# A change to a kernel

A Trainium2 kernel in raw Bass. Each change is traced through the code before it is run; then its result is given, and at the end why.

## The inputs

From the reference program:

~~~python
kernel_name = 'mk_cond_resid_d1_seqx_r2_6301cc'
_drawn_inputs = setup_inputs
def setup_inputs(seed: int=0):
    np.random.seed(seed)
    _w = jnp.asarray
    def _rec_inputs():
        import jax
        import jax.numpy as jnp
        _rk = jax.random.key(seed)
        x = -0.0002928 + 1 * jax.random.normal(jax.random.fold_in(_rk, 1), (8, 512, 512), jnp.float32)
        _lenS = 512 - jax.random.randint(jax.random.fold_in(_rk, 7), (8,), 0, max(1, 512 // 4) + 1, jnp.int32)
        _lenS2 = 512 - jax.random.randint(jax.random.fold_in(_rk, 8), (8,), 0, max(1, 512 // 4) + 1, jnp.int32)
        cond_1024 = 0.0061147 + 1.02565 * jax.random.normal(jax.random.fold_in(_rk, 11), (8, 512), jnp.float32)
        return (x, cond_1024)
    x, cond_1024 = _rec_inputs()
    def _L0_cond_setup():
        import jax, jax.numpy as jnp
        import numpy as np
        D_MODEL = 512
        NUM_HEADS = 16
        HEAD_DIM = D_MODEL // NUM_HEADS
        def _split_heads(t):
            B, S, _ = t.shape
            return t.reshape(B, S, NUM_HEADS, HEAD_DIM).transpose(0, 2, 1, 3)
        key = jax.random.key(seed)
        ks = jax.random.split(key, 8)
        B, S = (4, 512)
        scale = 1.0 / np.sqrt(D_MODEL)
        return {'x': jax.random.normal(ks[0], (B, S, D_MODEL), jnp.float32), 'tokens': jax.random.normal(ks[1], (B, 1, D_MODEL), jnp.float32), 'Wq': jax.random.normal(ks[2], (D_MODEL, D_MODEL), jnp.float32) * scale, 'bq': jnp.zeros((D_MODEL,), jnp.float32), 'Wk': jax.random.normal(ks[3], (D_MODEL, D_MODEL), jnp.float32) * scale, 'bk': jnp.zeros((D_MODEL,), jnp.float32), 'Wv': jax.random.normal(ks[4], (D_MODEL, D_MODEL), jnp.float32) * scale, 'bv': jnp.zeros((D_MODEL,), jnp.float32)}
    _L0_cond_all = _L0_cond_setup()
    _L0_cond_in = {k: v for k, v in _L0_cond_all.items() if k in ('Wq', 'bq', 'Wk', 'bk', 'Wv', 'bv')}
    del _L0_cond_all
    return {'x': x, 'cond_1024': cond_1024, 'L0_cond_Wq': _L0_cond_in['Wq'], 'L0_cond_bq': _L0_cond_in['bq'], 'L0_cond_Wk': _L0_cond_in['Wk'], 'L0_cond_bk': _L0_cond_in['bk'], 'L0_cond_Wv': _L0_cond_in['Wv'], 'L0_cond_bv': _L0_cond_in['bv']}
def setup_inputs(seed=0):
    import zlib
    import numpy as np
    out = dict(_drawn_inputs(seed))
    spreads = {'L0_cond_bq': (0.0, 0.38), 'L0_cond_bk': (0.0, 0.8), 'L0_cond_bv': (0.0, 0.1)}
    factors = {}
    for name, (base, spread) in spreads.items():
        noise = np.random.default_rng([zlib.crc32(name.encode()), seed]).standard_normal(out[name].shape)
        drawn = base * np.exp(spread * noise) if base else spread * noise
        out[name] = jnp.asarray(drawn.astype(out[name].dtype))
    for name, factor in factors.items():
        out[name] = (out[name] * factor).astype(out[name].dtype)
    return out
~~~

## The kernel

This version passes the check below. Parts that the changes do not touch are left out, as marked.

~~~python
from contextlib import ExitStack
import concourse.bass as bass
from concourse import mybir
F32 = mybir.dt.float32
F32R = mybir.dt.float32r
ALU = mybir.AluOpType
ACT = mybir.ActivationFunctionType
AXX = mybir.AxisListType.X
P = 128
B, S, D = 8, 512, 512
H, HD = 16, 32
KC = D // P
G = B * KC
NSLOT = 3
NB = 2
SLOTS = 16
SCALE = float(HD) ** -0.5
FIN = 4
WARM, WARM_MORE, V_AHEAD, MORE_AT = 4, 2, 7, 22
MAX_LEAD = 9
FIRST_PROJ = (1, 2, 3, 3, 3, 3, 3, 2, 2, 2, 2, 2, 2, 2, 2, 2)
PROJ = (1, 1, 3, 3, 3, 3, 3, 3, 3, 3, 3, 2, 2, 1, 1, 1)
VALUES_AT, TOTALS_BEHIND = 1, 1
TURN_AT = 9
V_AT, X_AT, Q_HI_AT, K_HI_AT = 4, 5, 10, 16
Q_LO_AT, K_LO_AT = 11, 17
FINISH_AT = (1, 1, 1, 1)
SUMS_AT = (4, 6)
END_MAXIMA = ((1, 1, 1, 1, 1, 1, 1, 1, 1, 2, 2, 2, 2, 2, 2, 2), (1, 1, 0, 1, 1, 0, 1, 1, 0, 1, 1, 0, 1, 1, 0, 1),
              (1, 0, 1, 1, 0, 1, 1, 0, 0, 0, 0, 0, 0, 0, 0, 0))
END_PROJ = ((0, 1, 3, 3, 3, 3, 3, 3, 2, 1, 1, 1, 2, 2, 2, 2), (1, 1, 1, 1, 0, 0, 0, 0, 0, 0, 0, 0, 0, 0, 0, 0))
END_Q_HI_AT, END_Q_LO_AT, END_K_HI_AT, END_K_LO_AT, END_V_AT = 6, 7, 10, 11, 4
END_VALUES_AT = ((), (8, 14), (9, 13), (4, 9))
END_SUMS_AT = 12
POOL_ADDS = 2
END_KEY_SUMS_AT = (5, 9)
END_BANKS = ((1, 8, 3), (2, 11, 4))
LAST_EARLY = (0, 1)
LAST_ORDER = (0, 2, 3)
ADD_FIRST = 0
def cond_attention(nc, xT, condT, wqT, wkT, wvT, biasT, outT):
    with ExitStack() as ctx:
        def sb(name, shape, dt=F32):
            return ctx.enter_context(nc.sbuf_tensor(name, shape, dt))
        def sem(name):
            return ctx.enter_context(nc.semaphore(name))
        Qs = sb("Qs", [P, NSLOT, 4, S], F32R)
        Ks = sb("Ks", [P, NSLOT, 4, S], F32R)
        Pt = sb("Pt", [P, KC, 4, S])
        A = sb("A", [P, 4, S])
        room = nc.sbuf_base
        sb("weights", [P, 6, KC, D])
        after = room + 4 * 4 * KC * D
# ... lines 54 to 60 left out
        Xh = sb("Xh", [P, 2, KC, S], F32R)
        Xl = sb("Xl", [P, 2, KC, S], F32R)
        V = sb("V", [P, 2, KC, D])
# ... lines 64 to 80 left out
        bank = [ctx.enter_context(nc.psum_tensor(f"bank{i}", [P, 512], F32)) for i in range(8)]
        MXB = bank[0:2]
        STB = bank[2:4]
        OB = bank[4:6]
        RB = bank[6:8]
        d_c = sem("d_c")
        d_b = sem("d_b")
        d_w = [[sem(f"d_w{i}{kc}") for kc in range(KC)] for i in range(3)]
        d_x0 = [sem(f"d_x0{kc}") for kc in range(KC)]
        d_x = [sem(f"d_x{i}") for i in range(2)]
        d_st = [[sem(f"d_st{i}{qk}") for qk in range(2)] for i in range(NSLOT)]
        d_mr = [sem(f"d_mr{i}") for i in range(2)]
        d_ks = sem("d_ks")
        d_res = sem("d_res")
# ... lines 95 to 116 left out
        v_mx = sem("v_mx")
        v_mt = sem("v_mt")
        v_s = sem("v_s")
        v_f = sem("v_f")
# ... lines 121 to 125 left out
        t_pj = sem("t_pj")
        t_vj = sem("t_vj")
        t_mx = sem("t_mx")
        t_st = sem("t_st")
# ... lines 130 to 135 left out
        RANGES = ((0, 1), (1, 2), (2, 4))
        turns = {}
        def ring_bank(use):
            return RB[turns[use] % NB]
        def freed(use):
            kind, g = use
            return {"q": (v_lo, 2 * g + 1), "k": (v_lo, 2 * g + 2), "v": (a_v, g + 1)}[kind]
        def v_bank():
            return ring_bank(("v", G - 1))
        def k_bank():
            return ring_bank(("k", G - 1))
# ... lines 147 to 156 left out
        def st_bank(u):
            return (STB + [v_bank(), MXB[1]])[st_bank_of[u]] if u >= SLOTS * (G - 3) else STB[st_bank_of[u]]
        def o_bank(g):
            return {G - 3: k_bank(), G - 2: OB[1], G - 1: OB[0]}[g] if g >= G - 3 else OB[g % 2]
        def sums_bank(g):
            return MXB[0] if g == G - 2 else o_bank(G - 3)
        def hi_part(qk, g):
            return A[:, qk, :].bitcast(F32R) if g == 1 else hi[:, qk, :]
        def lo_part(qk, g):
            return A[:, 2 + qk, :].bitcast(F32R) if g == 1 else lo[:, qk, :]
        def parts_before(g):
            return {0: None, 1: None, 2: 0}.get(g, g - 1)
        def stacked(qk, g):
            return (Xh, Xl)[qk][:, 0, :, :] if g == G - 1 else (Qs, Ks)[qk][:, g % NSLOT, :, :]
        def exponentials(g):
            return Pt2 if g in (G - 3, G - 1) else Pt
        def added_up(g):
            return {G - 4: V[:, 0, :, :], G - 3: A2[:, :, :], G - 1: V[:, 0, :, :]}.get(g, A[:, :, :])
        def res_rows(g):
            i = g - (G - 4)
            return (hi, lo)[i // 2][:, i % 2, :].bitcast(F32) if i >= 0 else res[:, :]
        def out_rows(g):
            return ends[:, g - (G - 4), :] if g >= G - 4 else ot[:, :]
        def st_unit(g, kc, j):
            return SLOTS * g + 4 * kc + j + 1
        def finished(g, i):
            return FIN * g + i
        def due(t, n, at, ahead, first=0):
            g = t - at // SLOTS + ahead
            return g if n == at % SLOTS and first <= g < G else None
        def tensor_program(e):
            order = []
            def take(use):
                turns[use] = len(order)
                order.append(use)
                if len(order) > NB:
                    e.wait_ge(*freed(order[-1 - NB]))
                return ring_bank(use)
            def x_wait(b, kc):
                if b == 0:
                    e.wait_ge(v_x, kc + 1)
                else:
                    e.wait_ge(p_x, KC * (b - 1) + kc + 1)
            def project_qk(qk, g, n):
# ... lines 201 to 214 left out
                if n == 11:
                    m.then_inc(t_pj, 1)
            def weights_wait(qk, c, i):
                if i == 0:
                    e.wait_ge(a_w, 2 * c + qk + 1)
                elif i == 2 and c < 2:
                    e.wait_ge(v_w, 2 * c + qk + 1)
                elif i == 2:
                    e.wait_ge(p_w, KC + 2 * (c - 2) + qk + 1)
            def warm_up():
                e.wait_ge(v_c, 2)
                for i in range(WARM):
                    e.matmul(MXB[0][:, 0:256], res[:, 0:P], res[:, 0:256], start=True, stop=True)
            def warm_up_more():
                for i in range(WARM_MORE):
                    e.matmul(MXB[0][:, 0:64], res[:, 0:P], res[:, 0:64], start=True, stop=True)
# ... lines 231 to 253 left out
            def project_v(g, n):
# ... lines 255 to 266 left out
                if n == 11:
                    m.then_inc(t_vj, 1)
            def project(kind, g, n):
                if kind == "v":
                    project_v(g, n)
                else:
                    project_qk("qk".index(kind), g, n)
            def maxima(u, total=None):
                g, m = divmod(u, SLOTS)
                qc, j = divmod(m, 4)
                sl = g % NSLOT
                q, k = stacked(0, g), stacked(1, g)
                if u >= 2:
                    e.wait_ge(v_mx, u - 1)
                if total is not None:
                    e.wait_ge(v_f, finished(total, 1))
                if m == 0:
                    e.wait_ge(d_st[sl][0], 16 * 3 * (g // NSLOT + 1))
                    e.wait_ge(d_st[sl][1], 16 * 3 * (g // NSLOT + 1))
                e.matmul(MXB[u % 2][:, :], q[0:96, j, qc * P:(qc + 1) * P], k[0:96, j, :],
                         start=True, stop=True).then_inc(t_mx, 1)
            def scores(g, n):
                kc, j = divmod(n, 4)
                q, k = stacked(0, g), stacked(1, g)
                if n == 0:
                    e.wait_ge(d_mr[g % 2], 64 * (g // 2 + 1))
                    if g < NSLOT:
                        e.wait_ge(p_ks, g + 1)
                    if g == G - 1:
                        e.wait_ge(d_ks, 16)
                u = SLOTS * g + n
                if st_bank_before[u] >= 0:
                    e.wait_ge(a_e, st_bank_before[u] + 1)
                elif u < 2:
                    e.wait_ge(a_tc, 5 + u)
                elif st_bank_of[u] == 2:
                    e.wait_ge(a_v, G)
                else:
                    e.wait_ge(v_mx, SLOTS * G)
                e.matmul(st_bank(u)[:, :], k[0:98, j, kc * P:(kc + 1) * P], q[0:98, j, :],
                         start=True, stop=True).then_inc(t_st, 1)
            def values(g, chunks):
                b, c = divmod(g, KC)
                if 0 in chunks:
                    if g == G - 3:
                        e.wait_ge(v_ml, 1)
                    elif g >= G - 2:
                        e.wait_ge(v_f, finished(g - 3, FIN))
                    elif g >= 2:
                        e.wait_ge(v_f, finished(g - 2, FIN))
                if g == 0:
                    e.wait_ge(v_tb, 6)
                for kc in chunks:
                    if c == 0:
                        e.wait_ge(a_v, KC * b + kc + 1)
                    e.wait_ge(a_e, st_unit(g, kc, 3))
                    for j in range(4):
                        h = 4 * c + j
                        m = e.matmul(o_bank(g)[32 * j:32 * j + 32, :], V[:, b % 2, kc, h * HD:(h + 1) * HD],
                                     exponentials(g)[:, kc, j, :], start=(kc == 0), stop=(kc == KC - 1))
                    m.then_inc(t_pv, 1)
            def totals(g, bk):
                e.wait_ge(v_s, 2 * (g + 1))
                for j in range(4):
                    m = e.matmul(bk[32 * j:32 * j + 32, 0:16], sel[:, :], part_sums[:, g % 2, j, :],
                                 start=True, stop=True)
                m.then_inc(t_l, 1)
            def end_totals(g):
                e.wait_ge(v_mx, SLOTS * G)
                e.wait_ge(v_f, finished(g - 1, 1))
                totals(g, MXB[0])
            def last_sums(g, parts):
                for kc in parts:
                    if kc == 0:
                        if g == G - 1:
                            e.wait_ge(v_f, finished(G - 3, FIN))
                            e.wait_ge(v_a, 1)
                        else:
                            e.wait_ge(v_f, finished(G - 3, 1))
                            e.wait_ge(p_a, 3 * g + POOL_ADDS)
                    else:
                        e.wait_ge(a_e, st_unit(g, kc, 3))
                    for j in range(4):
                        m = e.matmul(sums_bank(g)[32 * j:32 * j + 32, :], ones[:, :],
                                     added_up(g)[:, j, :] if kc == 0 else exponentials(g)[:, kc, j, :],
                                     start=(kc == 0), stop=(kc == KC - 1))
                if KC - 1 in parts:
                    m.then_inc(t_l, 1)
# ... lines 355 to 381 left out
            done = V_AHEAD
            for u in range(SLOTS + MAX_LEAD):
                maxima(u)
                if u in (2, 3):
                    condition_sum(u - 2, 2)
                more = 2 if u < MORE_AT else 3
                for k, g, n in first[done:done + more]:
                    project(k, g, n)
                done += more
            for k, g, n in first[done:]:
                project(k, g, n)
            for t in range(G - 4):
                work = [(k, t + 3, n) for k in "vqk" for n in range(12)]
                done = 0
                for n in range(SLOTS):
                    scores(t, n)
                    u = SLOTS * (t + 1) + n + MAX_LEAD
                    maxima(u, t - 2 if n == VALUES_AT + 1 and t >= 2 else None)
                    count = (PROJ if t else FIRST_PROJ)[n]
                    for k, g, i in work[done:done + count]:
                        project(k, g, i)
                    done += count
                    if n == VALUES_AT and t >= 1:
                        values(t - 1, range(TOTALS_BEHIND))
                        if t >= 2:
                            e.wait_ge(v_mx, u)
                            totals(t - 2, MXB[(u + 1) % 2])
                        values(t - 1, range(TOTALS_BEHIND, KC))
            u = SLOTS * (G - 3) + MAX_LEAD
            work = [(k, G - 1, n) for k in "qkv" for n in range(12)]
            done = 0
            for i in range(4):
                t = G - 4 + i
                for n in range(SLOTS):
                    scores(t, n)
                    count = END_MAXIMA[i][n] if i < 3 else 0
                    todo = work[done:done + END_PROJ[i][n] if i < 2 else 0]
                    done += len(todo)
                    for m in range(count):
                        maxima(u, t - 2 if i == 0 and n == VALUES_AT + 1 and m == 0 else None)
                        u += 1
                        if m < count - 1:
                            for k, g, p in todo[:1]:
                                project(k, g, p)
                            todo = todo[1:]
                    for k, g, p in todo:
                        project(k, g, p)
                    if i == 0 and n == VALUES_AT:
                        values(t - 1, range(TOTALS_BEHIND))
                        e.wait_ge(v_mx, u - 1)
                        totals(t - 2, MXB[u % 2])
                        values(t - 1, range(TOTALS_BEHIND, KC))
                    elif i == 1 and n in END_VALUES_AT[i]:
                        values(t - 1, (0, 1) if n == END_VALUES_AT[i][0] else (2, 3))
                    elif i < 2:
                        pass
                    elif n == END_VALUES_AT[i][0]:
                        values(t - 1, (0,))
                        end_totals(t - 3)
                        values(t - 1, (1, 2, 3) if len(END_VALUES_AT[i]) == 1 else (1,))
                    elif n in END_VALUES_AT[i]:
                        values(t - 1, (2, 3))
                    if i == 3 and n == END_SUMS_AT:
                        end_totals(G - 3)
                        values(G - 1, LAST_EARLY)
                        last_sums(G - 2, (0,) + tuple(range(POOL_ADDS + 1, KC)))
            last_sums(G - 1, LAST_ORDER)
            values(G - 1, tuple(range(len(LAST_EARLY), KC)))
        def scalar_program(e):
            def w_hi(qk, c):
                e.wait_ge(d_w[qk][c], 16)
                e.activation(Wh[:, qk, c, :], wraw[qk][:, c, :], ACT.Copy).then_inc(a_w, 1)
            def wv_hi(kc):
                e.wait_ge(d_w[2][kc], 16)
                e.activation(Wvh[:, kc, :], wraw[2][:, kc, :], ACT.Copy).then_inc(a_wv, 1)
            def x0_hi(kc):
                e.wait_ge(d_x0[kc], 16)
                e.activation(Xh[:, 0, kc, :], xraw[:, kc, :], ACT.Copy).then_inc(a_x, 1)
            def x_hi(b, kc):
                n = KC * (b - 1) + kc
                e.wait_ge(d_x[n % 2], 16 * (n // 2 + 1))
                if b >= 2 and kc == 0:
                    e.wait_ge(t_pj, 2 * KC * (b - 1))
                    e.wait_ge(t_vj, KC * (b - 1))
                e.activation(Xh[:, b % 2, kc, :], xr[:, n % 2, :], ACT.Copy).then_inc(a_x, 1)
            def copy_part(qk, i):
                c0, c1 = RANGES[i]
                e.wait_ge(t_tc, 2 * i + qk + 1)
                e.activation(part[qk][:, c0 * P:c1 * P], STB[qk][:, c0 * P:c1 * P], ACT.Copy).then_inc(a_tc, 1)
            def qk_hi(qk, g):
                b, c = divmod(g, KC)
                e.wait_ge(t_pj, 2 * g + qk + 1)
                if b == 0:
                    e.wait_ge(v_tb, 2 * min(c, 2) + qk + 1)
                if (before := parts_before(g)) is not None:
                    e.wait_ge(d_st[before % NSLOT][qk], 16 * 3 * (before // NSLOT + 1))
                e.activation(hi_part(qk, g), ring_bank(("qk"[qk], g))[:, :], ACT.Identity,
                             bias=tb[:, qk, c, b:b + 1]).then_inc(a_hi, 1)
            def v_copy(g):
                b, c = divmod(g, KC)
                e.wait_ge(t_vj, g + 1)
                if b >= 2 and c == 0:
                    e.wait_ge(t_pv, KC * KC * (b - 1))
                e.activation(V[:, b % 2, c, :], ring_bank(("v", g))[:, :], ACT.Copy).then_inc(a_v, 1)
            def exps(g, n):
                kc, j = divmod(n, 4)
                u = SLOTS * g + n
                if n == 0 and g == G - 3:
                    e.wait_ge(t_pj, 2 * G)
                elif j == 0 and g >= 1 and g != G - 3:
                    before = g - 1 if g < G - 3 else g - 2
                    e.wait_ge(t_pv, KC * before + kc + 1)
                    e.wait_ge(p_a, 3 * before + max(kc, 1))
                e.wait_ge(t_st, u + 1)
                e.activation(exponentials(g)[:, kc, j, :], st_bank(u)[:, :], ACT.Exp, scale=SCALE).then_inc(a_e, 1)
            e.wait_ge(v_c, 1)
# ... lines 498 to 528 left out
            x_hi(1, 2)
            qk_hi(0, 2)
            qk_hi(1, 2)
            for t in range(G):
                for n in range(SLOTS):
                    exps(t, n)
                    if (g := due(t, n, V_AT, 3, 3)) is not None and g < G - 1:
                        v_copy(g)
                    if t == G - 3 and n == END_V_AT:
                        v_copy(G - 1)
                    if (g := due(t, n, X_AT, 3, 3)) is not None and g + KC < G:
                        x_hi(g // KC + 1, g % KC)
                    if (g := due(t, n, Q_HI_AT if t < G - 4 else END_Q_HI_AT, 3, 3)) is not None:
                        qk_hi(0, g)
                    if (g := due(t, n, K_HI_AT, 3, 3)) is not None and g < G - 1:
                        qk_hi(1, g)
                    if t == G - 4 and n == END_K_HI_AT:
                        qk_hi(1, G - 1)
        def vector_program(e):
            def w_lo(qk, c):
                e.wait_ge(a_w, 2 * c + qk + 1)
                e.tensor_tensor(Wl[:, qk, c, :], wraw[qk][:, c, :], Wh[:, qk, c, :].bitcast(F32),
                                ALU.subtract).then_inc(v_w, 1)
            def x0_lo(kc):
                e.wait_ge(a_x, kc + 1)
                e.tensor_tensor(Xl[:, 0, kc, :], xraw[:, kc, :], Xh[:, 0, kc, :].bitcast(F32),
                                ALU.subtract).then_inc(v_x, 1)
            def bias(qk, i):
                c0, c1 = RANGES[i]
                e.wait_ge(t_tb, 2 * i + qk + 1)
                if i == 0 and qk == 0:
                    e.wait_ge(v_b2, 1)
                e.tensor_tensor(tb[:, qk, c0:c1, :],
                                OB[0][:, (qk * KC + c0) * B:(qk * KC + c1) * B].rearrange("p (c b) -> p c b", b=B),
                                b2[:, qk, c0:c1].unsqueeze(2).to_broadcast([P, c1 - c0, B]), ALU.add).then_inc(v_tb, 1)
            def qk_lo(qk, g):
                b, c = divmod(g, KC)
                e.wait_ge(a_hi, 2 * g + qk + 1)
                if (before := parts_before(g)) is not None:
                    e.wait_ge(d_st[before % NSLOT][qk], 16 * 3 * (before // NSLOT + 1))
                e.scalar_tensor_tensor(lo_part(qk, g), ring_bank(("qk"[qk], g))[:, :], tb[:, qk, c, b:b + 1],
                                       hi_part(qk, g).bitcast(F32), ALU.add, ALU.subtract).then_inc(v_lo, 1)
            def row_maxima(u):
                g, m = divmod(u, SLOTS)
                qc, j = divmod(m, 4)
                if m == 0 and g >= 2:
                    e.wait_ge(p_ml, g - 1)
                to = k_bank() if g == G - 1 else mf[:, g % 2, :]
                e.wait_ge(t_mx, u + 1)
                e.reduce_max(to[:, 4 * j + qc:4 * j + qc + 1], MXB[u % 2][:, :], AXX).then_inc(v_mx, 1)
            def last_parts():
                e.wait_ge(v_mx, SLOTS * G)
                e.wait_ge(v_mt, G - 2)
                m, g = k_bank()[:, 0:16], G - 1
                e.tensor_copy(mx[:, g % 2, 0:16], m).then_inc(v_mh, 1)
                e.wait_ge(v_mh, 1)
                e.tensor_tensor(mx[:, g % 2, 16:32], m, mx[:, g % 2, 0:16].bitcast(F32),
                                ALU.subtract).then_inc(v_ml, 1)
            def maxima_turned(g):
                if g < G - 1:
                    e.wait_ge(p_ml, g + 1)
                else:
                    e.wait_ge(v_ml, 1)
                if g >= 2:
                    e.wait_ge(d_mr[g % 2], 64 * (g // 2))
                e.transpose(mt[:, g % 2, :], mx[:, g % 2, :].bitcast(F32)).then_inc(v_mt, 1)
            def key_sums(g, i):
                if i == 0:
                    e.wait_ge(p_a, 3 * (g + 1))
                    if g >= 2:
                        e.wait_ge(t_l, g - 1)
                e.tensor_reduce(part_sums[:, g % 2, 2 * i:2 * i + 2, :].rearrange("p j n -> p (j n)"),
                                added_up(g)[:, 2 * i:2 * i + 2, :].rearrange("p j (n i) -> p (j n) i", i=32), AXX, ALU.add,
                                apply_transpose=True).then_inc(v_s, 1)
            def sums_inverted(g, bk):
                e.wait_ge(t_l, g + 1)
                if g >= 1:
                    e.wait_ge(v_f, finished(g - 1, FIN))
                e.reciprocal(rc[:, :], bk[:, 0:16]).then_inc(v_f, 1)
            def last_sums_inverted(g):
                e.wait_ge(t_l, g + 1)
                e.wait_ge(v_f, finished(g - 1, FIN))
                e.transpose(rr[:, :], sums_bank(g)[:, :]).then_inc(v_s, 1)
                e.wait_ge(v_s, g + G - 1)
                e.reciprocal(rc[:, :], rr[:, :].rearrange("p (n i) -> p n i", i=32)[:, :, 0]).then_inc(v_f, 1)
            def add_first():
                e.wait_ge(v_s, 2 * (G - 3))
                e.wait_ge(a_e, st_unit(G - 1, 1, 3))
                e.tensor_tensor(added_up(G - 1), Pt2[:, 0, :, :], Pt2[:, 1, :, :], ALU.add).then_inc(v_a, 1)
            def inverse_turned(g):
                e.wait_ge(v_f, finished(g, 1))
                e.transpose(rr[:, :].rearrange("p (n i) -> p n i", i=32),
                            rc[:, :].unsqueeze(2).to_broadcast([P, 16, 32])).then_inc(v_f, 1)
            def normalised(g):
                O = o_bank(g)
                e.wait_ge(v_f, finished(g, 2))
                e.wait_ge(t_pv, KC * (g + 1))
                e.tensor_tensor(O[:, :], O[:, :], rr[:, :], ALU.mult).then_inc(v_f, 1)
            def added(g):
                O = o_bank(g)
                c = g % KC
                e.wait_ge(v_f, finished(g, 3))
                if g < G - 4:
                    e.wait_ge(d_res, 16 * (g + 1))
                else:
                    e.wait_ge(d_res_last, 64)
                if 1 <= g < G - 4:
                    e.wait_ge(d_out, 16 * g)
                e.scalar_tensor_tensor(out_rows(g), O[:, :], bqk[:, 2, c:c + 1], res_rows(g),
                                       ALU.add, ALU.add).then_inc(v_f, 1)
# ... lines 639 to 650 left out
            for g in (0, 1):
                for qk in (0, 1):
                    bias(qk, g)
                    qk_lo(qk, g)
            for u in range(SLOTS + MAX_LEAD):
                row_maxima(u)
                if u in (2, 3):
                    bias(u - 2, 2)
                if u == SLOTS + 3:
                    maxima_turned(0)
            for qk in (0, 1):
                qk_lo(qk, 2)
            u = SLOTS + MAX_LEAD
            for t in range(G - 3):
                for n in range(SLOTS):
                    for _ in range(1 if t < G - 4 else END_MAXIMA[0][n]):
                        row_maxima(u)
                        u += 1
                    if (g := due(t, n, TURN_AT, 1, 1)) is not None:
                        maxima_turned(g)
                    if (g := due(t, n, Q_LO_AT if t < G - 4 else END_Q_LO_AT, 3, 3)) is not None:
                        qk_lo(0, g)
                    if t == G - 4 and n == END_K_LO_AT:
                        qk_lo(1, G - 1)
                    if (g := due(t, n, FINISH_AT[0], -2)) is not None:
                        sums_inverted(g, MXB[u % 2])
                    if (g := due(t, n, FINISH_AT[1], -2)) is not None:
                        inverse_turned(g)
                    if (g := due(t, n, FINISH_AT[2], -2)) is not None:
                        normalised(g)
                    if (g := due(t, n, FINISH_AT[3], -2)) is not None:
                        added(g)
                    if (g := due(t, n, K_LO_AT, 3, 3)) is not None:
                        qk_lo(1, g)
                    if (g := due(t, n, SUMS_AT[0], -1)) is not None and g < G - 5:
                        key_sums(g, 0)
                    if (g := due(t, n, SUMS_AT[1], -1)) is not None and g < G - 5:
                        key_sums(g, 1)
            def finish(g):
                sums_inverted(g, MXB[0])
                inverse_turned(g)
                normalised(g)
                added(g)
            maxima_turned(G - 2)
            for n in range(SLOTS):
                row_maxima(SLOTS * (G - 1) + n)
                if n in END_KEY_SUMS_AT:
                    key_sums(G - 5, END_KEY_SUMS_AT.index(n))
            last_parts()
            maxima_turned(G - 1)
            finish(G - 5)
            for g in (G - 4, G - 3):
                key_sums(g, 0)
                key_sums(g, 1)
            finish(G - 4)
            if not ADD_FIRST:
                add_first()
            finish(G - 3)
            if ADD_FIRST:
                add_first()
            for g in (G - 2, G - 1):
                last_sums_inverted(g)
                inverse_turned(g)
                normalised(g)
                added(g)
        def pool_program(e):
            def x_lo(b, kc):
                n = KC * (b - 1) + kc
                e.wait_ge(a_x, KC + n + 1)
                e.tensor_tensor(Xl[:, b % 2, kc, :], xr[:, n % 2, :], Xh[:, b % 2, kc, :].bitcast(F32),
                                ALU.subtract).then_inc(p_x, 1)
            def parts(g):
                e.wait_ge(v_mx, SLOTS * (g + 1))
                if g >= 2:
                    e.wait_ge(v_mt, g - 1)
# ... lines 726 to 729 left out
            def add(g, kc):
                if kc == 1 and g == 0:
                    for qk in (0, 1):
                        e.wait_ge(d_st[1][qk], 16 * 3)
                if kc == 1 and g == G - 4:
                    e.wait_ge(t_pv, KC * (G - KC))
                elif kc == 1 and g == G - 3:
                    e.wait_ge(t_vj, G)
                elif kc == 1 and g == G - 2:
                    e.wait_ge(v_s, 2 * (G - 4))
# ... lines 740 to 752 left out
            for sl in range(NSLOT):
                e.memset(Ks[96:98, sl, :, :].bitcast(F32), -1.0).then_inc(p_ks, 1)
            e.wait_ge(p_ks, NSLOT)
            for kc in range(KC):
                e.wait_ge(a_wv, kc + 1)
# ... lines 758 to 784 left out
        def sync_program(e):
            def w(i, n):
                e.dma_start(wraw[i][:, n, :], wdram[i][n]).then_inc(d_w[i][n], 16)
            def load_x0(kc):
                e.dma_start(xraw[:, kc, :], xT[0, kc * P:(kc + 1) * P, :]).then_inc(d_x0[kc], 16)
            def stack(qk, g):
                sl = g % NSLOT
                dst = stacked(qk, g)
                if g == G - 1:
                    e.wait_ge(t_pj, 2 * (G - KC))
                    e.wait_ge(t_vj, G - KC)
                elif g >= NSLOT and qk == 0:
                    e.wait_ge(t_st, SLOTS * (g - NSLOT + 1))
                e.wait_ge(a_hi, 2 * g + qk + 1)
                for r in ((0, 1), (0, 2))[qk]:
                    e.dma_start(dst[r:96:3, :, :].bitcast(F32),
                                hi_part(qk, g).bitcast(F32)).then_inc(d_st[sl][qk], 16)
                e.wait_ge(v_lo, 2 * g + qk + 1)
                r = (2, 1)[qk]
                e.dma_start(dst[r:96:3, :, :].bitcast(F32),
                            lo_part(qk, g).bitcast(F32)).then_inc(d_st[sl][qk], 16)
            def maxima_rows(g):
                if NSLOT <= g < G - 1:
                    e.wait_ge(t_st, SLOTS * (g - NSLOT + 1))
                e.wait_ge(v_mt, g + 1)
                rows = stacked(0, g)[96:98, :, :].rearrange("h j (q a i) -> h (j q) a i", a=4, i=32)
                for a in range(4):
                    e.dma_start(rows[:, :, a, :].bitcast(F32),
                                mt[32 * a:32 * a + 32, g % 2, :]).then_inc(d_mr[g % 2], 16)
            def load_x(b, kc):
                n = KC * (b - 1) + kc
                if n >= 2:
                    e.wait_ge(p_x, n - 1)
                e.dma_start(xr[:, n % 2, :], xT[b, kc * P:(kc + 1) * P, :]).then_inc(d_x[n % 2], 16)
            def load_res(g):
                b, c = divmod(g, KC)
                if g >= G - 4:
                    for qk in (0, 1):
                        e.wait_ge(d_st[(G - 1) % NSLOT][qk], 16 * 3 * ((G - 1) // NSLOT + 1))
                elif g >= 1:
                    e.wait_ge(v_f, finished(g - 1, FIN))
                e.dma_start(res_rows(g), xT[b, c * P:(c + 1) * P, :]).then_inc(d_res if g < G - 4 else d_res_last, 16)
            def store(g):
                b, c = divmod(g, KC)
                e.wait_ge(v_f, finished(g, FIN))
                e.dma_start(outT[b, c * P:(c + 1) * P, :], out_rows(g)).then_inc(d_out, 16)
            load_x0(0)
# ... lines 832 to 850 left out
            maxima_rows(0)
            stack(0, 2)
            stack(1, 2)
            for t in range(G - 3):
                b, kc = divmod(t + 3, KC)
                if b + 1 < B and t >= 1:
                    load_x(b + 1, kc)
                if t >= 2:
                    load_res(t - 2)
                if t >= 1:
                    stack(0, t + 2)
                    stack(1, t + 2)
                if t >= 2:
                    store(t - 2)
                if t == G - 4:
                    e.wait_ge(t_pj, 2 * (G - KC))
                    e.wait_ge(t_vj, G - KC)
                    e.dma_start(Xl[96:98, 0, :, :].bitcast(F32), Ks[96:98, 0, :, :].bitcast(F32)).then_inc(d_ks, 16)
                    stack(0, G - 1)
                maxima_rows(t + 1)
            stack(1, G - 1)
            load_res(G - 5)
            maxima_rows(G - 2)
            for g in range(G - 4, G):
# ... lines 875 to 881 left out
        def _(e):
            tensor_program(e)
        @block.scalar
        def _(e):
            scalar_program(e)
        @block.vector
        def _(e):
            vector_program(e)
        @block.gpsimd
        def _(e):
            pool_program(e)
        @block.sync
        def _(e):
            sync_program(e)
def kernel(x, cond_1024, L0_cond_Wq, L0_cond_bq, L0_cond_Wk, L0_cond_bk, L0_cond_Wv, L0_cond_bv):
# ... lines 897 to 899 left out
    def rows(a):
        return np.ascontiguousarray(np.asarray(a))
    def heads_inner(a):
        a = np.asarray(a)
        return a.reshape(KC, 4, HD, -1).transpose(0, 2, 1, 3).reshape(a.shape)
    def chunks(a):
        return a.reshape(KC, P, KC, P).transpose(2, 1, 0, 3).reshape(KC, P, D)
# ... lines 907 to 916 left out
    args = [nc.dram_tensor(n, a.shape, mybir.dt.from_np(a.dtype), kind="ExternalInput").ap()
            for n, a in arrays.items()]
    out = nc.dram_tensor("outT", (B, D, S), F32, kind="ExternalOutput").ap()
# ... lines 920 to 923 left out
~~~

## The check

Each version is built for the chip and then run in the instruction-level simulator with its race detector on. The run must end, and the outputs must be finite and agree with the reference within bounds. A version can fail by a data race, a semaphore race, a deadlock, NaN or inf, wrong values, a read of memory that it has not written, or a refusal by the build. The simulator fills memory that was never written with NaN and refuses most reads of bytes that still belong to an earlier tile.

## Change 1, to the kernel above

~~~diff
--- before.py
+++ after.py
@@ -26,18 +26,21 @@
 Q_LO_AT, K_LO_AT = 11, 17
 FINISH_AT = (1, 1, 1, 1)
 SUMS_AT = (4, 6)
-END_MAXIMA = ((1, 1, 1, 1, 1, 1, 1, 1, 1, 2, 2, 2, 2, 2, 2, 2), (1, 1, 0, 1, 1, 0, 1, 1, 0, 1, 1, 0, 1, 1, 0, 1),
-              (1, 0, 1, 1, 0, 1, 1, 0, 0, 0, 0, 0, 0, 0, 0, 0))
-END_PROJ = ((0, 1, 3, 3, 3, 3, 3, 3, 2, 1, 1, 1, 2, 2, 2, 2), (1, 1, 1, 1, 0, 0, 0, 0, 0, 0, 0, 0, 0, 0, 0, 0))
-END_Q_HI_AT, END_Q_LO_AT, END_K_HI_AT, END_K_LO_AT, END_V_AT = 6, 7, 10, 11, 4
-END_VALUES_AT = ((), (8, 14), (9, 13), (4, 9))
+EARLY = 7
+MAXIMA = ((1, 1, 1, 1, 2, 1, 1, 1, 2, 1, 1, 1, 2, 1, 1, 1), (1, 1, 1, 1, 2, 1, 1, 1, 2, 1, 1, 1, 2, 1, 1, 1), (1, 1, 1, 1, 2, 1, 1, 1, 2, 1, 1, 1, 2, 1, 1, 1), (1, 1, 1, 1, 1, 1, 1, 1, 1, 1, 1, 1, 1, 1, 0, 0), (1, 1, 1, 1, 1, 1, 1, 1, 1, 1, 1, 1, 1, 1, 1, 1), (0, 0, 0, 0, 0, 0, 0, 0, 0, 0, 0, 0, 0, 0, 0, 0))
+EARLY_V_AT, EARLY_Q_HI_AT, EARLY_Q_LO_AT, EARLY_K_HI_AT, EARLY_K_LO_AT = 17, 6, 7, 10, 11
+EARLY_PROJ = ((1, 1, 3, 3, 3, 3, 3, 3, 3, 3, 3, 2, 2, 1, 1, 1), (1, 1, 3, 3, 3, 3, 3, 3, 3, 3, 3, 2, 2, 1, 1, 1), (1, 1, 3, 3, 3, 3, 3, 3, 3, 3, 3, 2, 2, 1, 1, 1), (1, 1, 3, 3, 3, 3, 3, 3, 3, 3, 3, 2, 2, 1, 1, 1), (0, 0, 0, 0, 0, 0, 0, 0, 0, 0, 0, 0, 0, 0, 0, 0))
+LAST_V_AT = 17
+END_VALUES_AT = ((8, 14), (9, 13), (4, 9))
+END_TURN_AT = 2
+END_KEY_SUMS_AT = (8, 14)
 END_SUMS_AT = 12
 POOL_ADDS = 2
-END_KEY_SUMS_AT = (5, 9)
 END_BANKS = ((1, 8, 3), (2, 11, 4))
 LAST_EARLY = (0, 1)
 LAST_ORDER = (0, 2, 3)
 ADD_FIRST = 0
+KEY_SUMS_FIRST = 1
 def cond_attention(nc, xT, condT, wqT, wkT, wvT, biasT, outT):
     with ExitStack() as ctx:
         def sb(name, shape, dt=F32):
@@ -88,7 +91,7 @@
         d_w = [[sem(f"d_w{i}{kc}") for kc in range(KC)] for i in range(3)]
         d_x0 = [sem(f"d_x0{kc}") for kc in range(KC)]
         d_x = [sem(f"d_x{i}") for i in range(2)]
-        d_st = [[sem(f"d_st{i}{qk}") for qk in range(2)] for i in range(NSLOT)]
+        d_st = [[sem(f"d_st{i}{qk}") for qk in range(2)] for i in range(NSLOT + 1)]
         d_mr = [sem(f"d_mr{i}") for i in range(2)]
         d_ks = sem("d_ks")
         d_res = sem("d_res")
@@ -166,8 +169,20 @@
             return A[:, 2 + qk, :].bitcast(F32R) if g == 1 else lo[:, qk, :]
         def parts_before(g):
             return {0: None, 1: None, 2: 0}.get(g, g - 1)
+        def stack_home(g):
+            if g < G - 4:
+                return g % NSLOT, g // NSLOT + 1
+            return (NSLOT, 1) if g == G - 4 else ((g - 4) % NSLOT, (g - 4) // NSLOT + 2)
+        def stack_before(g):
+            return g - NSLOT if g < G - 4 else g - 4
+        def stack_landed(e, qk, g):
+            home, n = stack_home(g)
+            e.wait_ge(d_st[home][qk], 16 * 3 * n)
         def stacked(qk, g):
-            return (Xh, Xl)[qk][:, 0, :, :] if g == G - 1 else (Qs, Ks)[qk][:, g % NSLOT, :, :]
+            home, _ = stack_home(g)
+            return (Xh, Xl)[qk][:, 0, :, :] if home == NSLOT else (Qs, Ks)[qk][:, home, :, :]
+        def maxima_at(t, n):
+            return 1 if t < G - EARLY else MAXIMA[t - (G - EARLY)][n] if t < G - 1 else 0
         def exponentials(g):
             return Pt2 if g in (G - 3, G - 1) else Pt
         def added_up(g):
@@ -184,6 +199,12 @@
         def due(t, n, at, ahead, first=0):
             g = t - at // SLOTS + ahead
             return g if n == at % SLOTS and first <= g < G else None
+        def projected(t, n, at, early_at):
+            for g in (t + 3, t + 2):
+                slot = at if g < G - EARLY + 3 else early_at
+                if 3 <= g < G and SLOTS * (g - 3) + slot == SLOTS * t + n:
+                    return g
+            return None
         def tensor_program(e):
             order = []
             def take(use):
@@ -274,15 +295,14 @@
             def maxima(u, total=None):
                 g, m = divmod(u, SLOTS)
                 qc, j = divmod(m, 4)
-                sl = g % NSLOT
                 q, k = stacked(0, g), stacked(1, g)
                 if u >= 2:
                     e.wait_ge(v_mx, u - 1)
                 if total is not None:
                     e.wait_ge(v_f, finished(total, 1))
                 if m == 0:
-                    e.wait_ge(d_st[sl][0], 16 * 3 * (g // NSLOT + 1))
-                    e.wait_ge(d_st[sl][1], 16 * 3 * (g // NSLOT + 1))
+                    stack_landed(e, 0, g)
+                    stack_landed(e, 1, g)
                 e.matmul(MXB[u % 2][:, :], q[0:96, j, qc * P:(qc + 1) * P], k[0:96, j, :],
                          start=True, stop=True).then_inc(t_mx, 1)
             def scores(g, n):
@@ -292,7 +312,7 @@
                     e.wait_ge(d_mr[g % 2], 64 * (g // 2 + 1))
                     if g < NSLOT:
                         e.wait_ge(p_ks, g + 1)
-                    if g == G - 1:
+                    if g == G - 4:
                         e.wait_ge(d_ks, 16)
                 u = SLOTS * g + n
                 if st_bank_before[u] >= 0:
@@ -390,58 +410,49 @@
                 done += more
             for k, g, n in first[done:]:
                 project(k, g, n)
-            for t in range(G - 4):
-                work = [(k, t + 3, n) for k in "vqk" for n in range(12)]
-                done = 0
+            u, held = SLOTS + MAX_LEAD, None
+            for t in range(G):
+                i = t - (G - 3)
+                kinds = "vqk" if t < G - EARLY else "qkv"
+                if t < G - 3:
+                    work = [(k, t + 3, n) for k in kinds for n in range(12)]
+                    done = 0
                 for n in range(SLOTS):
                     scores(t, n)
-                    u = SLOTS * (t + 1) + n + MAX_LEAD
-                    maxima(u, t - 2 if n == VALUES_AT + 1 and t >= 2 else None)
-                    count = (PROJ if t else FIRST_PROJ)[n]
-                    for k, g, i in work[done:done + count]:
-                        project(k, g, i)
-                    done += count
-                    if n == VALUES_AT and t >= 1:
-                        values(t - 1, range(TOTALS_BEHIND))
-                        if t >= 2:
-                            e.wait_ge(v_mx, u)
-                            totals(t - 2, MXB[(u + 1) % 2])
-                        values(t - 1, range(TOTALS_BEHIND, KC))
-            u = SLOTS * (G - 3) + MAX_LEAD
-            work = [(k, G - 1, n) for k in "qkv" for n in range(12)]
-            done = 0
-            for i in range(4):
-                t = G - 4 + i
-                for n in range(SLOTS):
-                    scores(t, n)
-                    count = END_MAXIMA[i][n] if i < 3 else 0
-                    todo = work[done:done + END_PROJ[i][n] if i < 2 else 0]
+                    count = 0
+                    if t < G - EARLY:
+                        count = (PROJ if t else FIRST_PROJ)[n]
+                    elif t < G - 2:
+                        count = EARLY_PROJ[t - (G - EARLY)][n]
+                    todo = work[done:done + count]
                     done += len(todo)
-                    for m in range(count):
-                        maxima(u, t - 2 if i == 0 and n == VALUES_AT + 1 and m == 0 else None)
-                        u += 1
-                        if m < count - 1:
+                    for m in range(maxima_at(t, n)):
+                        if m > 0:
                             for k, g, p in todo[:1]:
                                 project(k, g, p)
                             todo = todo[1:]
+                        maxima(u, held)
+                        u, held = u + 1, None
                     for k, g, p in todo:
                         project(k, g, p)
-                    if i == 0 and n == VALUES_AT:
+                    if i < 0 and n == VALUES_AT and t >= 1:
                         values(t - 1, range(TOTALS_BEHIND))
-                        e.wait_ge(v_mx, u - 1)
-                        totals(t - 2, MXB[u % 2])
+                        if t >= 2:
+                            e.wait_ge(v_mx, u - 1)
+                            totals(t - 2, MXB[u % 2])
+                            held = t - 2
                         values(t - 1, range(TOTALS_BEHIND, KC))
-                    elif i == 1 and n in END_VALUES_AT[i]:
-                        values(t - 1, (0, 1) if n == END_VALUES_AT[i][0] else (2, 3))
-                    elif i < 2:
+                    elif i < 0:
                         pass
+                    elif i == 0 and n == END_VALUES_AT[i][0]:
+                        values(t - 1, (0, 1, 2, 3) if len(END_VALUES_AT[i]) == 1 else (0, 1))
                     elif n == END_VALUES_AT[i][0]:
                         values(t - 1, (0,))
                         end_totals(t - 3)
                         values(t - 1, (1, 2, 3) if len(END_VALUES_AT[i]) == 1 else (1,))
                     elif n in END_VALUES_AT[i]:
                         values(t - 1, (2, 3))
-                    if i == 3 and n == END_SUMS_AT:
+                    if t == G - 1 and n == END_SUMS_AT:
                         end_totals(G - 3)
                         values(G - 1, LAST_EARLY)
                         last_sums(G - 2, (0,) + tuple(range(POOL_ADDS + 1, KC)))
@@ -474,7 +485,7 @@
                 if b == 0:
                     e.wait_ge(v_tb, 2 * min(c, 2) + qk + 1)
                 if (before := parts_before(g)) is not None:
-                    e.wait_ge(d_st[before % NSLOT][qk], 16 * 3 * (before // NSLOT + 1))
+                    stack_landed(e, qk, before)
                 e.activation(hi_part(qk, g), ring_bank(("qk"[qk], g))[:, :], ACT.Identity,
                              bias=tb[:, qk, c, b:b + 1]).then_inc(a_hi, 1)
             def v_copy(g):
@@ -532,18 +543,16 @@
             for t in range(G):
                 for n in range(SLOTS):
                     exps(t, n)
-                    if (g := due(t, n, V_AT, 3, 3)) is not None and g < G - 1:
+                    if (g := projected(t, n, V_AT, EARLY_V_AT)) is not None and g < G - 1:
                         v_copy(g)
-                    if t == G - 3 and n == END_V_AT:
+                    if SLOTS * t + n == SLOTS * (G - 4) + LAST_V_AT:
                         v_copy(G - 1)
                     if (g := due(t, n, X_AT, 3, 3)) is not None and g + KC < G:
                         x_hi(g // KC + 1, g % KC)
-                    if (g := due(t, n, Q_HI_AT if t < G - 4 else END_Q_HI_AT, 3, 3)) is not None:
+                    if (g := projected(t, n, Q_HI_AT, EARLY_Q_HI_AT)) is not None:
                         qk_hi(0, g)
-                    if (g := due(t, n, K_HI_AT, 3, 3)) is not None and g < G - 1:
+                    if (g := projected(t, n, K_HI_AT, EARLY_K_HI_AT)) is not None:
                         qk_hi(1, g)
-                    if t == G - 4 and n == END_K_HI_AT:
-                        qk_hi(1, G - 1)
         def vector_program(e):
             def w_lo(qk, c):
                 e.wait_ge(a_w, 2 * c + qk + 1)
@@ -565,7 +574,7 @@
                 b, c = divmod(g, KC)
                 e.wait_ge(a_hi, 2 * g + qk + 1)
                 if (before := parts_before(g)) is not None:
-                    e.wait_ge(d_st[before % NSLOT][qk], 16 * 3 * (before // NSLOT + 1))
+                    stack_landed(e, qk, before)
                 e.scalar_tensor_tensor(lo_part(qk, g), ring_bank(("qk"[qk], g))[:, :], tb[:, qk, c, b:b + 1],
                                        hi_part(qk, g).bitcast(F32), ALU.add, ALU.subtract).then_inc(v_lo, 1)
             def row_maxima(u):
@@ -661,48 +670,50 @@
             for qk in (0, 1):
                 qk_lo(qk, 2)
             u = SLOTS + MAX_LEAD
-            for t in range(G - 3):
+            for t in range(G - 1):
+                finish_at, sums_at = FINISH_AT, SUMS_AT
+                if t == G - 3:
+                    finish_at, sums_at = (99,) * FIN, (END_KEY_SUMS_AT if KEY_SUMS_FIRST == 2 else (99, 99))
                 for n in range(SLOTS):
-                    for _ in range(1 if t < G - 4 else END_MAXIMA[0][n]):
+                    for _ in range(maxima_at(t, n)):
                         row_maxima(u)
                         u += 1
-                    if (g := due(t, n, TURN_AT, 1, 1)) is not None:
+                    if t < G - 2 and (g := due(t, n, TURN_AT if t < G - 3 else END_TURN_AT, 1, 1)) is not None:
                         maxima_turned(g)
-                    if (g := due(t, n, Q_LO_AT if t < G - 4 else END_Q_LO_AT, 3, 3)) is not None:
+                    if (g := projected(t, n, Q_LO_AT, EARLY_Q_LO_AT)) is not None:
                         qk_lo(0, g)
-                    if t == G - 4 and n == END_K_LO_AT:
-                        qk_lo(1, G - 1)
-                    if (g := due(t, n, FINISH_AT[0], -2)) is not None:
+                    if t < G - 2 and (g := due(t, n, finish_at[0], -2)) is not None:
                         sums_inverted(g, MXB[u % 2])
-                    if (g := due(t, n, FINISH_AT[1], -2)) is not None:
+                    if t < G - 2 and (g := due(t, n, finish_at[1], -2)) is not None:
                         inverse_turned(g)
-                    if (g := due(t, n, FINISH_AT[2], -2)) is not None:
+                    if t < G - 2 and (g := due(t, n, finish_at[2], -2)) is not None:
                         normalised(g)
-                    if (g := due(t, n, FINISH_AT[3], -2)) is not None:
+                    if t < G - 2 and (g := due(t, n, finish_at[3], -2)) is not None:
                         added(g)
-                    if (g := due(t, n, K_LO_AT, 3, 3)) is not None:
+                    if (g := projected(t, n, K_LO_AT, EARLY_K_LO_AT)) is not None:
                         qk_lo(1, g)
-                    if (g := due(t, n, SUMS_AT[0], -1)) is not None and g < G - 5:
+                    if t < G - 2 and (g := due(t, n, sums_at[0], -1)) is not None:
                         key_sums(g, 0)
-                    if (g := due(t, n, SUMS_AT[1], -1)) is not None and g < G - 5:
+                    if t < G - 2 and (g := due(t, n, sums_at[1], -1)) is not None:
                         key_sums(g, 1)
             def finish(g):
                 sums_inverted(g, MXB[0])
                 inverse_turned(g)
                 normalised(g)
                 added(g)
-            maxima_turned(G - 2)
-            for n in range(SLOTS):
-                row_maxima(SLOTS * (G - 1) + n)
-                if n in END_KEY_SUMS_AT:
-                    key_sums(G - 5, END_KEY_SUMS_AT.index(n))
             last_parts()
             maxima_turned(G - 1)
             finish(G - 5)
-            for g in (G - 4, G - 3):
-                key_sums(g, 0)
-                key_sums(g, 1)
+            if KEY_SUMS_FIRST != 2:
+                key_sums(G - 4, 0)
+                key_sums(G - 4, 1)
+            if KEY_SUMS_FIRST:
+                key_sums(G - 3, 0)
+                key_sums(G - 3, 1)
             finish(G - 4)
+            if not KEY_SUMS_FIRST:
+                key_sums(G - 3, 0)
+                key_sums(G - 3, 1)
             if not ADD_FIRST:
                 add_first()
             finish(G - 3)
@@ -788,13 +799,10 @@
             def load_x0(kc):
                 e.dma_start(xraw[:, kc, :], xT[0, kc * P:(kc + 1) * P, :]).then_inc(d_x0[kc], 16)
             def stack(qk, g):
-                sl = g % NSLOT
+                sl, _ = stack_home(g)
                 dst = stacked(qk, g)
-                if g == G - 1:
-                    e.wait_ge(t_pj, 2 * (G - KC))
-                    e.wait_ge(t_vj, G - KC)
-                elif g >= NSLOT and qk == 0:
-                    e.wait_ge(t_st, SLOTS * (g - NSLOT + 1))
+                if g >= NSLOT and g != G - 4 and qk == 0:
+                    e.wait_ge(t_st, SLOTS * (stack_before(g) + 1))
                 e.wait_ge(a_hi, 2 * g + qk + 1)
                 for r in ((0, 1), (0, 2))[qk]:
                     e.dma_start(dst[r:96:3, :, :].bitcast(F32),
@@ -804,8 +812,8 @@
                 e.dma_start(dst[r:96:3, :, :].bitcast(F32),
                             lo_part(qk, g).bitcast(F32)).then_inc(d_st[sl][qk], 16)
             def maxima_rows(g):
-                if NSLOT <= g < G - 1:
-                    e.wait_ge(t_st, SLOTS * (g - NSLOT + 1))
+                if g >= NSLOT and g != G - 4:
+                    e.wait_ge(t_st, SLOTS * (stack_before(g) + 1))
                 e.wait_ge(v_mt, g + 1)
                 rows = stacked(0, g)[96:98, :, :].rearrange("h j (q a i) -> h (j q) a i", a=4, i=32)
                 for a in range(4):
@@ -820,7 +828,7 @@
                 b, c = divmod(g, KC)
                 if g >= G - 4:
                     for qk in (0, 1):
-                        e.wait_ge(d_st[(G - 1) % NSLOT][qk], 16 * 3 * ((G - 1) // NSLOT + 1))
+                        stack_landed(e, qk, G - 1)
                 elif g >= 1:
                     e.wait_ge(v_f, finished(g - 1, FIN))
                 e.dma_start(res_rows(g), xT[b, c * P:(c + 1) * P, :]).then_inc(d_res if g < G - 4 else d_res_last, 16)
@@ -857,18 +865,20 @@
                     load_x(b + 1, kc)
                 if t >= 2:
                     load_res(t - 2)
-                if t >= 1:
+                if 1 <= t <= G - EARLY:
                     stack(0, t + 2)
                     stack(1, t + 2)
                 if t >= 2:
                     store(t - 2)
-                if t == G - 4:
+                if t == G - EARLY:
                     e.wait_ge(t_pj, 2 * (G - KC))
                     e.wait_ge(t_vj, G - KC)
                     e.dma_start(Xl[96:98, 0, :, :].bitcast(F32), Ks[96:98, 0, :, :].bitcast(F32)).then_inc(d_ks, 16)
-                    stack(0, G - 1)
+                if t >= G - EARLY:
+                    stack(0, t + 3)
                 maxima_rows(t + 1)
-            stack(1, G - 1)
+                if t >= G - EARLY:
+                    stack(1, t + 3)
             load_res(G - 5)
             maxima_rows(G - 2)
             for g in range(G - 4, G):
~~~

### Trace

1. Hunks in order.
- Constants: new `MAXIMA`, `EARLY*`, `LAST_V_AT`, `END_TURN_AT`, `KEY_SUMS_FIRST`. `END_VALUES_AT` loses its first entry, and `END_KEY_SUMS_AT` becomes (8, 14).
- `d_st` gains a fourth pair.
- `stack_home`, `stack_before`, `stack_landed` and `stacked`: group 28 goes to Xh/Xl instead of group 31.
- New `maxima_at` and `projected`.
- Tensor: `maxima` and `scores` waits change, and one loop over t replaces two.
- Scalar: V, Q and K copies go through `projected`.
- Vector: one loop to G-2 with `finish_at` and `sums_at`, and a reordered tail.
- Sync: `stack`, `maxima_rows` and `load_res` waits change, along with the stack order from t=25.

2. Count of maxima (G=32, G-EARLY=25). u starts at 25, and 25 trips of 16 give 425. The MAXIMA rows sum to 19, 19, 19, 14, 16, 0, total 87. 425+87=512=16*32, so every unit is issued once, on both engines, since both call `maxima_at`.

3. Stack homes. Groups 24..27 use slots 0,1,2,0 with counts 9,9,9,10. Group 28 is (3,1). Group 29 gives 25%3=1 and 25//3+2=10; group 30 gives (2,10); group 31 gives (0,11). Each count is one above its slot's previous use. `stack_before` gives 25, 26 and 27 for groups 29..31, which are the previous occupants, so `e.wait_ge(t_st, SLOTS * (stack_before(g) + 1))` guards the overwrite.

4. Is Xh/Xl half 0 free for group 28? At sync t=25 the waits are t_pj 56 and t_vj 28, covering groups 24..27 (batch 6, half 0). Batch 7 uses half 1. The -1 rows are copied under d_ks, and `scores` waits for d_ks at g == G - 4. Closed by those two waits.

5. Do the stacks arrive without a cycle?
- u=448 is met by tensor at t=26, n=4. It needs stack(1,28), behind maxima_rows(26), whose v_mt 27 comes at vector t=25, n=9 after unit 436 (parts(26) needs v_mx 432). It is available.
- u=464 is at t=27, n=1 and needs v_lo 60, from vector t=26, n=11.
- u=480 is at t=27, n=14; qk_lo(1,30) is at t=27, n=11.
- u=496 is at t=29, n=0; qk_lo(1,31) is at t=28, n=11.
No wait looks forward.

6. Ring of two banks. Order at 25 is q28, k28, v28, with cumulative work 1,2,5,8,11,14,17,20,23,26. v28 starts at n=9 and waits v_lo 57, produced at vector n=7. k29 starts at t=26, n=5 and waits a_v 29, which scalar gives after exps(26,1). Each 36-unit row is used up. The last three uses are q31, k31, v31, so `k_bank()` is RB[0] and `v_bank()` is RB[1]. v_copy(31) is at t=29, n=1. `END_BANKS` is consumed in left-out lines, so the first third-bank score is not known, but its wait `a_v, G` is printed.

7. Totals. At t<=28, tensor writes totals into MXB[u%2] after n=1's maxima, and vector reads the same MXB[u%2], u being equal on both sides. The next maxima has `held` and waits for finished(total,1). This handoff is sound where vector's finish is at n=1. end_totals(27), (28) and (29) come at t=30, t=31 and END_SUMS_AT, matching the tail finishes.

8. Does vector run a finish at t=29? The code sets `finish_at, sums_at = (99,) * FIN, (... else (99, 99))` with KEY_SUMS_FIRST=1. The value 99 looks like "never", but it goes through `due`: `g = t - at // SLOTS + ahead`, returned if `n == at % SLOTS`. 99//16=6 and 99%16=3. At t=29, n=3, ahead -2: g=29-6-2=21, and 0<=21<32. The guard `t < G - 2` is 29<30, true. So vector issues sums_inverted(21), inverse_turned(21), normalised(21) and added(21) a second time. For sums_at with ahead -1, g=22, so key_sums(22,0) and key_sums(22,1) also repeat.

9. Do the waits in these repeated calls block? sums_inverted(21) needs t_l 22 and v_f 84. v_f is already 108 after group 26. normalised needs t_pv 88, passed. added needs d_res 352 and d_out 336, passed. key_sums(22) needs p_a 69 and t_l 21, passed. Nothing holds them, so they execute without a hang.

10. What does the repeated reciprocal touch? After n=3, u=500, so `MXB[u % 2]` is MXB[0]. It reads MXB[0][:, 0:16]. Tensor's maxima(500) writes MXB[0] after only `e.wait_ge(v_mx, u - 1)`, that is v_mx 499. Row maxima 499 is u's predecessor and was issued before the reciprocal, so v_mx 499 is reached before the reciprocal begins. `held` is None at this point. The matmul and the reciprocal therefore touch one bank with no edge between them. The Trainium skill's PSUM page says a TensorE write and a VectorE read of one bank and quadrant at once raise PSUM_COLLISION and give wrong reads.

11. Further unordered pairs.
- added(21) writes `ot` after d_out 336 only, while store(26), released by v_f 108, may still be reading `ot`.
- added(21) reads `res`, and load_res(27) is released by the same v_f 108, so its DMA write is not ordered with that read.
- v_f goes to 112 before finish(27). There `finished(27, 1)`=109 is already met, so inverse_turned(27) reads rc with no effective wait on the reciprocal just before it. The Trainium skill's VectorE page says the drain does not make such a read safe.

12. Values are damaged too. normalised(21) rewrites o_bank(21)=OB[1], which holds group 27's finished product awaiting finish(27), and multiplies it by the inverse of stray maxima. Output for group 27 would be wrong. The early v_f and v_s also release later waits (for instance pool's `v_s, 2 * (G - 4)`).

13. Weighing. The stack homes, ring and maxima counts hold. The fault is the sentinel 99 decoding to n=3 of t=29 and replaying groups 21 and 22. The first thing met is the reciprocal on MXB[0] against maxima(500), unordered on every schedule, ahead of the wrong values for group 27. No deadlock follows, since counters only run ahead. The forecast is that the race detector stops the run with a data race.

Verdict before the run: it fails with a data race (chance of passing: 3 in 100).

### Result

The version failed with a data race.

~~~text
PsumBankConflict: PSUM bank conflict (core 0): DVE READ(bank0) and the earlier PE WRITE(bank0) both use PSUM bank 0, partitions 0-31, and nothing orders them: the earlier instruction is PE instruction #2716 and engine DVE is only synchronized with PE instructions through #2714.
Prior Instruction I-4297 :  PE Matmult wait:S[v_mx]>=499 out=[dt.float32@bank0_set:[[512, 128], [1, 512]]] in=[dt.float32r@Ks_set:[[6144, 96], [1, 512]], dt.float32r@Qs_set+128:[[6144, 96], [1, 128]]] start_tensor_calc=True stop_tensor_calc=True tile_size=(128, 128) tile_position=(0, 0)  update:S[t_mx]++1
Current Instruction I-7970 : DVE Reciprocal wait:S[v_f]>=84 out=[dt.float32@rc_set:[[16, 128], [1, 16]]] in=[dt.float32@bank0_set:[[512, 128], [1, 16]]]  update:S[v_f]++1
~~~

## Trying a fix

Steps 8 and 10 found this. The message's DVE Reciprocal, with `S[v_f]>=84` = `finished(20, FIN)`, is the repeated `sums_inverted(21)`; its PE Matmult, with `S[v_mx]>=499`, is `maxima(500)` on bank 0. Both sentinel tuples need a value that `due` never matches, in place of 99.

~~~diff
--- before.py
+++ after.py
@@ -674,5 +674,5 @@
                 finish_at, sums_at = FINISH_AT, SUMS_AT
                 if t == G - 3:
-                    finish_at, sums_at = (99,) * FIN, (END_KEY_SUMS_AT if KEY_SUMS_FIRST == 2 else (99, 99))
+                    finish_at, sums_at = (SLOTS * G,) * FIN, (END_KEY_SUMS_AT if KEY_SUMS_FIRST == 2 else (SLOTS * G,) * 2)
                 for n in range(SLOTS):
                     for _ in range(maxima_at(t, n)):
~~~

`SLOTS * G` is 512, so `due` gives 29-32-2=-5 or 29-32-1=-4, both below `first`, and no finish or key sum runs at t=29. The counts then fit: v_f is 108 before `finish(27)`, v_s is 56 before `key_sums(28, 0)` and 60 before `last_sums_inverted(30)`, which waits for 61. The remaining risk is a second fault that the replay hid, in the left-out pool adds or the `END_BANKS` tables; the printed waits show none. Chance of passing: 83 in 100.

The patched version passed the check.

The run confirms that the check passes once nothing is replayed at t=29; it was not run on a chip. The patch cures the fault: the repeated calls are no longer issued, no wait is added, and nothing of the change is given up. The two tuples were tested together, so neither is proven alone. `due` still decodes any integer, so a test for "never" inside it would be another place to mend.

## Why change 1 failed

The deciding rule, from the Trainium skill's PSUM page, is that two engines may not use one bank and quadrant at the same time, so a wait must order them. In the kernel before the change, the vector loop `range(G - 3)` stopped at t=28 and no 99 existed.

A chip would be harmed: a PSUM collision and bad reads are possible, and by the code `normalised(21)` rescales OB[1], group 27's product, whatever the timing (not run).

The trace in hindsight. The verdict of a data race was right. Steps 8 and 10 decided it. Step 10 credits v_mx 499 to row maxima 499, but `row_maxima(498)` supplies it; the conclusion stands.

Step 12 is false in its example that early counts release "pool's `v_s, 2 * (G - 4)`": `key_sums(0)` to `key_sums(27)` bring v_s to 56 by t=28, so that wait is met properly. The `v_s` waits released early begin with those for 58, in `totals(28)` and `add_first`, and go on with 60 in `totals(29)` and with 61 and 62 in `last_sums_inverted`. Its "inverse of stray maxima" is also false: MXB[0] holds raw score products, not maxima.

The failing run stopped at the reciprocal, so it did not test the further races of step 11 or the damage of step 12. The patched version has none of them, as the replay is gone. Step 6 left `END_BANKS` open on left-out lines, and the pass turned up no fault there.

To carry over. When a schedule constant is set to an out-of-range value to disable a call, put that value through the decoding function: here division and modulo by SLOTS turned 99 into a valid earlier group, whose waits had long been met.
